# Gated graph message passing with binned scatter, summation and output layers

A Trainium2 kernel in Tile, and a series of changes to it. Each change is traced through the code, then its result is given.

The main loop walks `seq`, groups of four 128-edge tiles, and runs each group through staggered stages: a filter network on TensorE and ScalarE, a one-hot gather of rows of h, a product on VectorE, and a scatter by SWDGE into DRAM buffers with `CAP[k]` rows per bin of 128 nodes. Supergroups form epochs that rotate over three buffers, and the sums of one epoch run while the next one is scattered. In some groups, called paired, edges of the second two tiles are placed beside edges of the first two that fall in the same bin, and the leftover rows travel with a later host group. `tc.manual_schedule` keeps the code order on TensorE, VectorE, ScalarE and the sync engine, and Tile adds the semaphores and the waits for slots. Checks collected in `bad` lead to a slower general path under `tc.If(flag > 0)`.

## The inputs

The reference program's inputs, by name, type and shape:

~~~text
x: float32 [12500, 128]
src: int32 [400000]
dst: int32 [400000]
edge_attr_20: float32 [400000, 20]
edge_weight: float32 [400000]
L0_gnn_W_in2f: float32 [128, 128]
L0_gnn_W_f1: float32 [128, 20]
L0_gnn_b_f1: float32 [128]
L0_gnn_W_f2: float32 [128, 128]
L0_gnn_b_f2: float32 [128]
L0_gnn_W_o1: float32 [128, 128]
L0_gnn_b_o1: float32 [128]
L0_gnn_W_o2: float32 [128, 128]
L0_gnn_b_o2: float32 [128]
~~~

## The kernel

This version passes the check below. Parts that the changes do not touch are left out, as marked.

~~~python
import math
from contextlib import ExitStack
import concourse.bass as bass
import concourse.tile as tile
from concourse import mybir
from concourse._compat import with_exitstack
from concourse.masks import make_identity
F32 = mybir.dt.float32
BF = mybir.dt.bfloat16
I32 = mybir.dt.int32
F16 = mybir.dt.float16
U8 = mybir.dt.uint8
AF = mybir.ActivationFunctionType
ALU = mybir.AluOpType
AX = mybir.AxisListType
ET = mybir.EngineType
PSUM = bass.MemoryType.PSUM
P = 128
EPS = 1e-5
ALPHA, MU = 0.01, 2.5
ZS = MU * (1.0 - ALPHA) * math.sqrt(2.0)
GC = (1.0 - ALPHA) / ZS
LIN = ALPHA / GC
SUP = 8
GRP = 4
WIN = 42
PARTS = (56, 56, 56, 56, 46, 36, 36, 26, 16, 7)
EVERY = 4
WIDER = 0.17
SENT_LAST = 2
BUFS = 3
SIGMA = 5.8
ROW = P + 1
BIG = 2047.0
ZP = 128
ROUND = 12582912.0
NOBIN_ROW = float(1 << 17)
# ... lines 38 to 57 left out
):
    nc = tc.nc
    N, D = x.shape
    R, E = f_t.shape
    NT = E // P
    assert D == P and E % P == 0
    NB = (N + P - 1) // P
    LASTB = N - (NB - 1) * P
    def chunks(total, step):
        return [(a, min(step, total - a)) for a in range(0, total, step)]
    def bin_rows(t, b, n):
        return t[b * P:(b + n) * P, :].rearrange("(b p) f -> p b f", p=P)
    sups = chunks(NT, SUP)
    NS = len(sups)
    PER = SUP // GRP
    NG = (NT + GRP - 1) // GRP
    eps_of, left = [], NS
    for n in PARTS:
        n = min(n, left)
        if n:
            eps_of.append((NS - left, n))
# ... lines 79 to 81 left out
    EPOCHS = len(eps_of)
    CAP, ZMIN = [], []
    for a, n in eps_of:
        paired = n if 0 < len(CAP) < len(eps_of) - SENT_LAST else 0
        mean = (n + WIDER * paired / EVERY) * SUP * P * P / N
        dev = SIGMA * math.sqrt((n + 2 * WIDER * paired / EVERY) * SUP * P * P / N)
        CAP.append(math.ceil((mean + dev) / P) * P)
        ZMIN.append(max(0, math.floor((n * SUP * P * P / N - dev) / ZP) * ZP) if len(ZMIN) < BUFS else 0)
    assert all(c <= CAP[k % BUFS] for k, c in enumerate(CAP)) and (EPOCHS - 1) // BUFS < GRP
    Q = [c // P for c in CAP]
    ROWS = 2 * max(Q)
    SPAN = [ROWS // q for q in Q]
    assert all(NB * c + P < NOBIN_ROW and c < BIG - 1 for c in CAP)
    const = ctx.enter_context(tc.tile_pool(name="const", bufs=1))
    dram = ctx.enter_context(tc.tile_pool(name="dram", bufs=1, space=bass.MemoryType.DRAM))
    h_dram = dram.tile([N + P, 3 * D], BF, name="h_dram")
    rel_dram = dram.tile([1, E], U8, name="rel_dram")
    SPILL = P + int(BIG) + max(CAP)
    stores = [dram.tile([NB * CAP[k] + SPILL, ROW], F32, name=f"buf{k}") for k in range(min(BUFS, EPOCHS))]
    bufs = [stores[k % BUFS][0:NB * CAP[k], :] for k in range(EPOCHS)]
    wide = [stores[k % BUFS][0:NB * CAP[k] + SPILL, :] for k in range(EPOCHS)]
    tab = dram.tile([N + P, D], F32, name="tab")
    NEWS = 20
    BATCH = 6
    STACK = 6 * R
    w_parts = dram.tile([2 * (STACK + 3), P], BF, name="w_parts")
    f_parts = dram.tile([STACK * (NS - NEWS), SUP * P], BF, name="f_parts")
    ident = const.tile([P, P], F32, name="ident")
    eps = const.tile([P, 1], F32, name="eps")
    nc.vector.memset(eps, EPS)
    ones1 = const.tile([1, P], F32, name="ones1")
    pcol = const.tile([P, 1], F32, name="pcol")
    nc.gpsimd.iota(pcol, pattern=[[0, 1]], base=0, channel_multiplier=1,
                   allow_small_or_imprecise_dtypes=True)
    prow = const.tile([P, 1], F32, name="prow")
    late = const.tile([P, 1], F32, name="late")
    nrow = const.tile([P, 1], F32, name="nrow")
    pneg = const.tile([P, 1], F32, name="pneg")
    def rows_in_thirds():
        nc.vector.tensor_scalar(prow, pcol, float(WIN), -float(WIN), op0=ALU.is_ge, op1=ALU.mult)
        nc.vector.tensor_add(prow, prow, pcol)
        nc.vector.tensor_scalar(late, pcol, float(2 * WIN), -float(WIN), op0=ALU.is_ge, op1=ALU.mult)
        nc.vector.tensor_add(prow, prow, late)
        nc.vector.tensor_scalar(nrow, prow, -1.0, None, op0=ALU.mult)
    irow = const.tile([P, P], F32, name="irow")
# ... lines 127 to 129 left out
    tri = const.tile([P, P], F16, name="tri")
    lift = const.tile([P, P], F32, name="lift")
    ones_h = const.tile([P, P], F16, name="ones_h")
    rest_h = const.tile([P, P], F16, name="rest_h")
    none = const.tile([P, NB], F16, name="none")
# ... lines 135 to 144 left out
    onesb = const.tile([P, P], F32, name="onesb")
    CH = 4 * P
    NC = (NT + CH - 1) // CH
    bad = const.tile([P, 5 + 2 * EPOCHS], F32, name="bad")
    lh = const.tile([P, 2, NC], F32, name="lh")
    EARLY = eps_of[-SENT_LAST][0]
    kept_tile = EARLY * SUP
    ix_kept = const.tile([P, NT - kept_tile], I32, name="ix_kept")
    kept_rows = dram.tile([P, NT - kept_tile, ROW], F32, name="kept_rows")
    hi_f = const.tile([P, NT], F32, name="hi_f")
    lo_w = const.tile([P, NT + NT % 2], BF, name="lo_b")
    lo_b = lo_w[:, 0:NT]
    w_sb = const.tile([P, NT], F32, name="w_sb")
    base_i = const.tile([1, NG], I32, name="base_i")
    agg = const.tile([P, NB * P], F32, name="agg")
    w_in = const.tile([P, P], F32, name="w_in")
    w_f1 = const.tile([P, P], F32, name="w_f1")
    w_f2 = const.tile([P, P], F32, name="w_f2")
    b2 = const.tile([P, 1], F32, name="b2")
    b1 = const.tile([P, 1], F32, name="b1")
    bz = const.tile([P, 1], F32, name="bz")
    mark = const.tile([P, GRP], F32, name="mark")
    w_o1 = const.tile([P, P], F32, name="w_o1")
    w_o2 = const.tile([P, P], F32, name="w_o2")
    bo2 = const.tile([P, P], F32, name="bo2")
    w1s = const.tile([P, P], BF, name="w1s")
    wls = const.tile([P, P], BF, name="wls")
    tri2 = const.tile([P, P], F16, name="tri2")
    both2 = const.tile([P, P], F16, name="both2")
    shift = const.tile([P, 1], F32, name="shift")
    spot = const.tile([P, 2], F32, name="spot")
    drow = const.tile([P, EPOCHS], F32, name="drow")
    CB = 2
    zero = const.tile([ZP, CB * max(c - z for c, z in zip(CAP[:BUFS], ZMIN)) * ROW // ZP], F32, name="zero")
    cleans = [(b, n) for b, n in chunks(NB - 1, CB)] + [(NB - 1, 1)]
    def clear(k, c, engine):
        b, n = cleans[c]
        if b == NB - 1:
            m = CAP[k] * ROW // ZP
            rows = bufs[k][b * CAP[k]:(b + 1) * CAP[k], :].rearrange("(p s) r -> p (s r)", p=ZP)
            for o, w in chunks(m, zero.shape[1]):
                engine.dma_start(rows[:, o:o + w], zero[:, :w])
            return None
        m = (CAP[k] - ZMIN[k]) * ROW // ZP
        rows = bufs[k][b * CAP[k]:(b + n) * CAP[k], :].rearrange("(b c) r -> b c r", c=CAP[k])[:, ZMIN[k]:, :]
        return engine.dma_start(rows.rearrange("b (p s) r -> p b (s r)", p=ZP),
                                zero[:, :n * m].rearrange("p (b m) -> p b m", b=n))
    HEAD = 4
    BY = 50
    x_sb = agg.rearrange("p (b d) -> p b d", d=D)
    mv = const.tile([P, NB, 2], F32, name="mv")
    rstd = const.tile([P, NB], F32, name="rstd")
    down = const.tile([P, NB], F32, name="down")
    def stats(pool, b):
        st = pool.tile([P, 6], F32, name="st")
# ... lines 200 to 216 left out
        def cut():
            nc.scalar.activation(xt[:, :n], kept[0][:, :n], AF.Relu)
# ... lines 219 to 249 left out
    def with_bias(unit, xr, engine):
        b, n, rows = unit
        engine.tensor_add(xr[:rows, :n], xr[:rows, :n], bo2[:rows].unsqueeze(1).to_broadcast([rows, n, P]))
    def half(unit, po, ge):
        w = width(unit)
        nc.tensor.matmul(po[:, :w], w_o1, agg[:, unit[0] * P:unit[0] * P + w], start=True, stop=True)
        nc.scalar.activation(ge[:, :w], po[:, :w], AF.Gelu, scale=ZS / LIN, bias=bz)
    def bent(unit, po, ge, sm):
        w = width(unit)
        nc.vector.tensor_add(sm[:, :w], po[:, :w], ge[:, :w])
# ... lines 260 to 270 left out
    with tc.tile_pool(name="ld", bufs=4) as ld, \
            tc.tile_pool(name="edge", bufs=2) as edge, \
            tc.tile_pool(name="cnt", bufs=3) as cnt, \
            tc.tile_pool(name="msg", bufs=6) as msg, \
            tc.tile_pool(name="row", bufs=4) as rowp, \
            tc.tile_pool(name="ps1", bufs=1, space=PSUM) as ps1, \
            tc.manual_schedule(engines={ET.PE, ET.DVE, ET.Activation, ET.SP}):
        marks = ps1.tile([P, GRP * P], F32, name="irow_ps")
        irow_ps = marks[:, 0:P]
        NF = 3
        fbufs = [ld.tile([P, SUP * P], F32, name=f"f{i}", bufs=1) for i in range(NF)]
        def fill(i, engine):
            engine.memset(fbufs[i], 1.0)
        FEW = 10 * SUP
        def parts_tile():
            return edge.tile([P, GRP, 3, D], BF, name="hs")
# ... lines 287 to 289 left out
        def bank(name):
            banks.append(banks.pop(0))
            return ps1.tile([P, GRP, P], F32, name=banks[-1])
# ... lines 293 to 299 left out
        def head_of(c):
            a, n = c * CH, min(CH, NT - c * CH)
            s0, m = a // GRP, (n + GRP - 1) // GRP
            rw = rowp.tile([P, ROWS, ROW], F32, name="rw").rearrange("p q r -> p (q r)")
# ... lines 304 to 345 left out
            def bounded():
                most = edge.tile([1, 1], F32, name="most")
# ... lines 348 to 358 left out
        front = rowp.tile([P, ROWS, P], F32, name="se", bufs=2)
        ds, ss = front[:, 0, :FEW].bitcast(I32), front[:, 1, :FEW].bitcast(I32)
        dsf, ssf = front[:, 2, :FEW], front[:, 3, :FEW]
        h_first = const.tile([P, 1, 3, D], BF, name="h_first")
# ... lines 363 to 376 left out
        spare = const.tile([P, 2], F32, name="spare")
# ... lines 378 to 399 left out
        def last_loads():
            nc.sync.dma_start(bo2, b_o2.to_broadcast([P, P]))
        groups = [(t0 + a, g) for t0, nt in sups for a, g in chunks(nt, GRP)]
        flow, rest_of = [], list(range(EARLY, NS))
        start, gap = eps_of[1][0], (eps_of[5][0] - eps_of[1][0]) // (NS - EARLY)
        for s in range(EARLY):
            flow.append(s)
            if s >= start and (s - start) % gap == gap - 1 and rest_of:
                flow.append(rest_of.pop(0))
        flow += rest_of
        place_of = {s: i for i, s in enumerate(flow)}
        seq = [s * PER + i for s in flow for i in range(PER) if s * PER + i < NG]
        def at(p):
            return seq[p] if p < len(seq) else NG
        def sup_at(p):
            return flow[p] if p < len(flow) else NS
        epoch = [k for k, (a, n) in enumerate(eps_of) for _ in range(n)]
        first = {a * PER: k for k, (a, n) in enumerate(eps_of)}
        loaded, onehot, bins_of, slots, hidden, taken = {}, {}, {}, {}, {}, {}
        paired, host, wanting, since_pair = {}, {}, [], 0
        met = h_first.rearrange("p b k d -> p (b k d)").bitcast(F16)
        ends_of = [(a + n) * PER - 1 for a, n in eps_of]
        for p, g in enumerate(seq):
            if g // PER >= EARLY:
                continue
            since_pair += 1
            if wanting and p >= wanting[0][0] + 5:
                host[g] = wanting.pop(0)[1]
                assert epoch[g // PER] == epoch[host[g] // PER]
            elif since_pair >= EVERY and epoch[g // PER] and g + 10 < ends_of[epoch[g // PER]]:
                paired[g] = len(paired)
                wanting.append((p, g))
                since_pair = 0
        assert not wanting and 2 * len(paired) <= met.shape[1]
        def load(s):
            if s >= NS:
                return
            t0, nt = sups[s]
            e0, n = t0 * P, nt * P
            if place_of[s] >= NEWS:
                i = place_of[s] - NEWS
                whole = fbufs[(NEWS + i // 2) % NF].bitcast(BF)
                if i % 2 == 0 and i < 2 * NF:
                    nc.vector.memset(whole[96:P, :], 1.0)
                fb = whole[:, i % 2 * SUP * P:(i % 2 + 1) * SUP * P]
                r0 = (s - NEWS) * STACK
                nc.sync.dma_start(fb[0:STACK, :n], f_parts[r0:r0 + STACK, :n])
                loaded[s] = (fb,)
                targets(s)
                return
            fb = fbufs[place_of[s] % NF]
            if s > 0:
                nc.sync.dma_start(fb[0:R, :n], f_t[:, e0:e0 + n])
            loaded[s] = (fb,)
            if s > 2:
                targets(s)
        def targets(s):
            t0, nt = sups[s]
            e0, n = t0 * P, nt * P
            rb = ld.tile([P, SUP * P], U8, name="rbc", bufs=3)
# ... lines 460 to 465 left out
        def window(s):
            hw = ld.tile([P, PER, D], BF, name="hw")
# ... lines 468 to 473 left out
        def pick_part(g):
            if g >= NG:
                return
            s, i = divmod(g, PER)
            if i == 0:
                onehot[s] = edge.tile([P, SUP * P], BF, name="oh", bufs=3)
            o, n = i * GRP * P, groups[g][1] * P
            oh = onehot[s][:, o:o + n]
            nc.scalar.activation(oh, loaded[s][1][:, o:o + n], AF.Abs, bias=pneg if s < FEW // SUP else nrow)
            nc.scalar.activation(oh, oh, AF.Relu, scale=-1.0, bias=onesb[:, 0:1])
        last = {}
        begins = {}
        def s_of(g):
            return g // PER
        def tiles_of(k):
            g = eps_of[k][0] * PER
            return sum(groups[i][1] for i in range(g, min(g + eps_of[k][1] * PER, NG)))
        def bins(g):
            if g >= NG:
                return
            t, n = groups[g]
            kept = s_of(g) >= EARLY
            so = cnt.tile([P, GRP + (not kept), NB], F16, name="so_kept" if kept else "so", bufs=2 if kept else 3)
            if g in first:
                k = first[g]
                m = FEW if g == 0 else tiles_of(k)
                if s_of(g) < EARLY:
                    begins[k] = (t, cnt.tile([P, max(n for _, n in eps_of) * SUP], F32, name="hic", bufs=2))
                else:
                    begins[k] = (t, cnt.tile([P, eps_of[k][1] * SUP], F32, name=f"hic{k}", bufs=1))
                nc.vector.tensor_scalar(begins[k][1][:, :m], hi_f[:, t:t + m], float(CAP[k]), -BIG, op0=ALU.mult, op1=ALU.add)
                last[k] = none
            k = epoch[s_of(g)]
            before = last[k]
            for j in range(n):
                since = before if j == 0 else so[:, j - 1]
                if g in paired and j % 2 == 0:
                    since = none
                nc.vector.scalar_tensor_tensor(so[:, j], irow_ps[:, :NB], hi_f[:, t + j:t + j + 1],
                                               since, op0=ALU.is_equal, op1=ALU.add)
            last[k] = so[:, n - 1]
            if g in paired:
                last[k] = so[:, GRP]
                nc.vector.scalar_tensor_tensor(so[:, GRP], so[:, 1], 2.0, before, op0=ALU.mult, op1=ALU.add)
            if g in host:
                last[k] = so[:, GRP]
                if row_of.get("k") != k:
                    row_of["k"] = k
                    nc.vector.tensor_scalar(bin_row, irow_ps[:, :NB], float(CAP[k]), -BIG, op0=ALU.mult, op1=ALU.add)
                nc.vector.scalar_tensor_tensor(so[:, GRP], bin_row, left_of[host[g]][1], so[:, GRP - 1],
                                               op0=ALU.is_equal, op1=ALU.add)
            bins_of[g] = (before, so, last[k])
        bin_row, row_of = rstd, {}
        counts = {}
        def count(g):
# ... lines 529 to 532 left out
            pc = ps1.tile([P, GRP * P], F32, name="pc")[:, :(GRP + 1) * NB].rearrange("p (j b) -> p j b", b=NB)
# ... lines 534 to 544 left out
            if g + 1 == BY:
                pt = ps1.tile([P, GRP * P], F32, name="ph")[:, :NB]
                nc.tensor.matmul(pt, ones_h, after, start=True, stop=True)
                mm = cnt.tile([P, 2], F32, name="mm")
                nc.vector.tensor_reduce(mm[:, 0:1], pt[:, :NB - 1], op=ALU.max, axis=AX.X)
                nc.vector.tensor_scalar(bad[:, 3:4], mm[:, 0:1], float(ZMIN[0]), None, op0=ALU.is_gt)
            if g + 1 in first or g + 1 == NG:
                k = epoch[g // PER]
                pt = ps1.tile([P, GRP, P], F32, name="ph")[:, 0, :NB]
                nc.tensor.matmul(pt, ones_h, after, start=True, stop=True)
                mm = cnt.tile([P, 2], F32, name="mm")
# ... lines 556 to 560 left out
        def read(g):
            if g >= NG:
                return
            n = groups[g][1] + (g in host)
            sl = cnt.tile([P, GRP + 1], F32, name="sl")
            pc = counts.pop(g)
            nc.vector.tensor_reduce(sl[:, :n], pc[:, :n], op=ALU.max, axis=AX.X)
            slots[g] = sl
        def number(g):
            if g >= NG:
                return
            (t, n), k = groups[g], epoch[g // PER]
            t0, hic = begins[k]
            if s_of(g) < EARLY:
                ix = cnt.tile([P, GRP + 1], I32, name="ix", bufs=8)
            else:
                ix = ix_kept[:, t - kept_tile:t - kept_tile + n]
            sl = slots.pop(g)
            taken[g] = ix
            if g in paired:
                key = cnt.tile([P, GRP], F32, name="key")
                nc.vector.scalar_tensor_tensor(key, sl[:, :n], BIG + CAP[k] - 2, hic[:, t - t0:t - t0 + n],
                                               op0=ALU.min, op1=ALU.add)
                keys_of[g] = key
                return
            nc.vector.scalar_tensor_tensor(ix[:, :n], sl[:, :n], BIG + CAP[k] - 1, hic[:, t - t0:t - t0 + n],
                                           op0=ALU.min, op1=ALU.add)
            if g in host:
                nc.vector.scalar_tensor_tensor(ix[:, GRP:], sl[:, GRP:], BIG + CAP[k] - 1, left_of[host[g]][1],
                                               op0=ALU.min, op1=ALU.add)
        keys_of, left_of, matched, apart_of = {}, {}, {}, {}
        def spread_keys(g):
            kt = ps1.tile([P, GRP * P], F32, name="pt")
            for j in range(2):
                nc.tensor.transpose(kt[:, j * P:(j + 1) * P], keys_of[g][:, j:j + 1].to_broadcast([P, P]), ident)
            matched[g] = kt
        def match(g):
            kt, key = matched[g], keys_of.pop(g)
            pp = edge.tile([P, 6 * P], F32, name="mt", bufs=2)
            o = 2 * paired[g]
            for i in range(2):
                nc.vector.scalar_tensor_tensor(pp[:, i * 2 * P:(i + 1) * 2 * P].rearrange("p (j e) -> p j e", j=2),
                                               kt[:, :2 * P].rearrange("p (j e) -> p j e", j=2), key[:, 2 + i:3 + i],
                                               onesb.unsqueeze(1).to_broadcast([P, 2, P]),
                                               op0=ALU.is_equal, op1=ALU.mult, accum_out=met[:, o + i:o + i + 1])
            matched[g] = (kt, pp)
        def rank_left(g):
            kt, i = matched[g][0], 2 * paired[g]
            at_ = kt[:, 2 * P:2 * P + 2]
            nc.tensor.matmul(at_, tri, met[:, i:i + 2], start=True, stop=False, skip_group_check=True)
            nc.tensor.matmul(at_[:, 1:2], ones_h, met[:, i:i + 1], start=False, stop=True, skip_group_check=True)
        def place_left(g):
            kt, pp = matched[g]
            at_ = cnt.tile([P, 2], F32, name="at")
            nc.vector.tensor_tensor(at_, spot, kt[:, 2 * P:2 * P + 2], op=ALU.subtract)
            nc.vector.tensor_tensor(pp[:, 4 * P:].rearrange("p (j e) -> p j e", j=2),
                                    irow_ps.unsqueeze(1).to_broadcast([P, 2, P]),
                                    at_.unsqueeze(2).to_broadcast([P, 2, P]), op=ALU.is_equal)
        left_at = {}
        def number_left(g):
            (po, at_), k = left_at.pop(g), epoch[s_of(g)]
            nc.vector.tensor_scalar(at_, po, NOBIN_ROW, drow[:, k:k + 1], op0=ALU.add, op1=ALU.min)
        def permute(g):
            pp, cd = matched.pop(g)[1], apart_of.pop(g)
            po = ps1.tile([P, GRP * P], F32, name="pt")
            for j in range(3):
                w = ROW + 1 if j == 2 else ROW
                for i in range(2):
                    o = (4 + i if j == 2 else 2 * i + j) * P
                    nc.tensor.matmul(po[:, j * (ROW + 1):j * (ROW + 1) + w], pp[:, o:o + P], cd[:, i, :w],
                                     start=(i == 0), stop=(i == 1))
            matched[g] = po
        def take_pairs(g):
            po, ms, k = matched.pop(g), mixed[g], epoch[s_of(g)]
            lt = cnt.tile([P, ROW + 1], F32, name="lt", bufs=2)
            at_ = cnt.tile([P, 1], F32, name="lat")
            o = 2 * (ROW + 1)
            left_at[g] = (lt[:, ROW:], at_)
            nc.scalar.activation(ms[:, 1::2, :], po[:, :o].rearrange("p (j r) -> p j r", j=2)[:, :, 0:ROW], AF.Copy)
            nc.scalar.activation(lt, po[:, o:o + ROW + 1], AF.Copy)
            left_of[g] = (lt[:, :ROW], at_)
        units_of = {}
        def new(g):
            return place_of[s_of(g)] >= NEWS
        def by_edge(g):
            return new(g) and s_of(g) < EARLY
        def hide(g):
# ... lines 648 to 651 left out
            pu = ps1.tile([P, GRP * P], F32, name=pu_names[0])
# ... lines 653 to 655 left out
        def bend(g):
# ... lines 657 to 659 left out
            ge = edge.tile([P, GRP * P], F32, name="ge")
            nc.scalar.activation(ge[:, :n], units_of[g][:, :n], AF.Gelu, scale=ZS)
            hidden[g] = ge
        def smooth(g):
# ... lines 664 to 669 left out
            sm = edge.tile([P, GRP * P], F32, name="sm", bufs=3)
# ... lines 671 to 674 left out
        def gather(g):
            if g >= NG:
                return
            n = groups[g][1] * P
            o = g % PER * GRP * P
            oh, hw = onehot[g // PER], loaded[g // PER][2]
            ph = ps1.tile([P, GRP * P], F32, name="ph")
            if by_edge(g):
                for j in range(groups[g][1]):
                    a = o + j * P
                    nc.tensor.matmul(ph[:, j * P:(j + 1) * P], oh[:3 * WIN, a:a + P], hw[:3 * WIN, g % PER, :],
                                     start=True, stop=True)
                rows_of[g] = ph
                return
            if g // PER < FEW // SUP:
                for q in range(3):
                    nc.tensor.matmul(ph[:, :n], hw[:, q * D:(q + 1) * D], oh[:, o:o + n], start=(q == 0), stop=(q == 2))
            else:
                nc.tensor.matmul(ph[:, :n], hw[:3 * WIN, g % PER, :], oh[:3 * WIN, o:o + n], start=True, stop=True)
            rows_of[g] = ph
        def take(g):
            if g >= NG:
                return
            n = groups[g][1] * P
            hg = edge.tile([P, GRP * P], F32, name="hg")
            if by_edge(g):
                t = groups[g][0]
                for j in range(groups[g][1]):
                    nc.scalar.activation(hg[:, j * P:(j + 1) * P], rows_of[g][:, j * P:(j + 1) * P], AF.Copy,
                                         scale=w_sb[:, t + j:t + j + 1])
                rows_of[g] = hg
                return
            nc.scalar.activation(hg[:, :n], rows_of[g][:, :n], AF.Copy)
            rows_of[g] = hg
        pws = {}
        def weigh(g):
            if g >= NG:
                return
            n = groups[g][1] * P
            pw = ps1.tile([P, GRP * P], F32, name="pw")
            pws[g] = pw
            if not new(g):
                nc.tensor.matmul(pw[:, :n], w_f2, hidden.pop(g)[:, :n], start=True, stop=True)
                return
            ge, fb, o = hidden.pop(g), loaded[g // PER][0], g % PER * GRP * P
            if not by_edge(g):
                nc.tensor.matmul(pw[:, :n], w_f2, ge[:, :n], start=True, stop=False)
                nc.tensor.matmul(pw[:, :n], wls, fb[:, o:o + n], start=False, stop=True)
                return
            for a in range(0, n, P):
                nc.tensor.matmul(pw[:, a:a + P], ge[:, a:a + P], w_f2, start=True, stop=False)
                nc.tensor.matmul(pw[:, a:a + P], fb[:, o + a:o + a + P], wls, start=False, stop=True)
        mixed = {}
        def mix(g):
            if g >= NG:
                return
            n = groups[g][1] * P
            if by_edge(g):
                t, n = groups[g]
                ms = msg.tile([P, GRP, ROW], F32, name="ms")
                pw, hg = pws.pop(g), rows_of.pop(g)
                if g in paired:
                    k = epoch[s_of(g)]
                    m, t0, hic = k // BUFS, *begins[k]
                    cd = msg.tile([P, 2, ROW + 1], F32, name="cd", bufs=2)
                    pw, hg = [v.rearrange("p (j f) -> p j f", f=P) for v in (pw, hg)]
                    nc.scalar.activation(taken[g][:, :2], keys_of[g][:, :2], AF.Copy)
                    nc.vector.tensor_tensor(cd[:, :, 0:P], pw[:, 2:], hg[:, 2:], op=ALU.mult)
                    nc.vector.tensor_tensor(ms[:, 0::2, 0:P], pw[:, :2], hg[:, :2], op=ALU.mult)
                    for to, a in ((cd, t + 2), (ms[:, 0::2], t)):
                        if m:
                            nc.scalar.activation(to[:, :, P], lo_b[:, a:a + 2], AF.Identity, bias=mark[:, m:m + 1])
                        else:
                            nc.scalar.activation(to[:, :, P], lo_b[:, a:a + 2], AF.Copy)
                    nc.scalar.activation(cd[:, :, P + 1], hic[:, t + 2 - t0:t + 4 - t0], AF.Identity, bias=shift)
                    apart_of[g] = cd
                    mixed[g] = ms
                    return
                nc.vector.tensor_tensor(ms[:, :n, 0:P], pw.rearrange("p (j f) -> p j f", f=P)[:, :n],
                                        hg.rearrange("p (j f) -> p j f", f=P)[:, :n], op=ALU.mult)
                places_in(g, ms)
                mixed[g] = ms
                return
            mt = edge.tile([P, 6 * P], F32, name="mt", bufs=2)[:, :GRP * P]
            if new(g):
                nc.vector.tensor_tensor(mt[:, :n], pws.pop(g)[:, :n], rows_of.pop(g)[:, :n], op=ALU.mult)
                mixed[g] = mt
                return
            nc.vector.scalar_tensor_tensor(mt[:, :n], pws.pop(g)[:, :n], b2, rows_of.pop(g)[:, :n],
                                           op0=ALU.add, op1=ALU.mult)
            mixed[g] = mt
        def turn(g):
            if by_edge(g):
                return
            n = groups[g][1]
            pt = ps1.tile([P, GRP, P], F32, name="pt")
            mt = mixed.pop(g)
            for j in range(n):
                if s_of(g) < EARLY:
                    nc.tensor.transpose(pt[:, j, :], mt[:, j * P:(j + 1) * P], ident)
                else:
                    nc.tensor.matmul(pt[:, j, :], mt[:, j * P:(j + 1) * P], w_o1, start=True, stop=True)
            mixed[g] = pt
        def send(g):
            if by_edge(g):
                scatter(g, mixed.pop(g))
                return
            t, n = groups[g]
            ms = msg.tile([P, GRP, ROW], F32, name="ms")
            places_in(g, ms)
            pt = mixed.pop(g)
            for j in range(n):
                nc.scalar.activation(ms[:, j, 0:P], pt[:, j], AF.Copy, scale=w_sb[:, t + j:t + j + 1])
            if s_of(g) >= EARLY:
                nc.scalar.dma_start(kept_rows[:, t - kept_tile:t - kept_tile + n, :], ms[:, :n, :])
                return
            scatter(g, ms)
# ... lines 792 to 829 left out
        def fetch(k, c):
# ... lines 831 to 834 left out
            rw = rowp.tile([P, ROWS, ROW], F32, name="rw")
# ... lines 836 to 838 left out
        def choose(k, c):
# ... lines 840 to 843 left out
            se = rowp.tile([P, ROWS, P], F32, name="se", bufs=2)
# ... lines 845 to 850 left out
        def add(k, b, q):
            g = b % GRP
            c, i = b // SPAN[k], b % SPAN[k]
            if q == 0 and g == 0:
                pgs[0] = bank("pg") if pu_names == ["pu"] else ps1.tile([P, GRP, P], F32, name="pg0")
# ... lines 856 to 877 left out
        def fold():
            dst = plain.pop(0)
            w = dst.shape[1]
            po = ps1.tile([P, GRP * P], F32, name=("pu", "ph")[len(folded) % 2])
# ... lines 882 to 885 left out
        AHEAD = 4
        def begin(k):
            for c in order_of[k][:AHEAD]:
                fetch(k, c)
        def parts(upto):
            nonlocal done
            from_here = done
            while done < upto:
                b, q = work[done]
                full = len(pu_names) > 1 and b % GRP == 0 and q == 0
                if full and from_here < done < upto < len(work) and upto - done <= GRP:
                    return
                add(summing, b, q)
                done += 1
        LANDED = 7
# ... lines 901 to 908 left out
        LEFT = 24
# ... lines 910 to 924 left out
        def single_bank(name):
            return ps1.tile([P, GRP, P], F32, name=name)
        onehot[0] = edge.tile([P, SUP * P], BF, name="oh", bufs=3)
        loaded[0] = (fbufs[0], None, h_first.rearrange("p b k d -> p (b k d)"))
        pu, pw, ph, pt = [ps1.tile([P, GRP * P], F32, name=name) for name in ("pu", "pw", "ph", "pt")]
        ge, hg = [edge.tile([P, GRP * P], F32, name=name) for name in ("ge", "hg")]
        sm = edge.tile([P, GRP * P], F32, name="sm", bufs=3)
        mt = edge.tile([P, 6 * P], F32, name="mt", bufs=2)[:, :GRP * P]
        ms = msg.tile([P, GRP, ROW], F32, name="ms")
        few = edge.tile([FEW, P], U8, name="few", bufs=1)
        rw = rowp.tile([P, ROWS, ROW], F32, name="rw")
# ... lines 936 to 1036 left out
        rw = rowp.tile([P, ROWS, ROW], F32, name="rw")
# ... lines 1038 to 1068 left out
        def rows_unit(b, n):
            rw = rowp.tile([P, ROWS, ROW], F32, name="rw")
            four = [rw[:, j * GRP:(j + 1) * GRP, 0:P] for j in range(3)]
            return dict(enumerate(rows_of_h(b, n, *four, parts_tile(), bank)))
        PIECE = 12
# ... lines 1074 to 1098 left out
        COUNT = len(steps)
        taken_steps = slot = 0
        def step():
            nonlocal taken_steps, slot, apart_by
            if opening:
                apart_by += 1
                if apart_by % 2 == 0:
                    opening.pop(0)()
                return
            slot += 1
            while taken_steps < COUNT and taken_steps * 3 * (eps_of[0][1] * PER - 22) < slot * COUNT:
                steps[taken_steps]()
                taken_steps += 1
        lo = hi = 0
        def chores(g):
# ... lines 1114 to 1148 left out
            if i >= sums_at:
                upto = len(work) - (LEFT if k == EPOCHS - 1 else spilled(k - 1))
                lo = upto * (i - sums_at) // (ng - sums_at)
                hi = upto * (i + 1 - sums_at) // (ng - sums_at)
            return k
        def stacked_weights():
            W = rowp.tile([P, ROWS, P], F32, name="se", bufs=2).rearrange("p q r -> p (q r)")
# ... lines 1156 to 1162 left out
            def for_pairs():
                nc.vector.scalar_tensor_tensor(tri2, irow_ps, pcol, tri, op0=ALU.is_gt, op1=ALU.add)
                nc.vector.tensor_scalar(both2, tri2, -1.0, 2.0, op0=ALU.mult, op1=ALU.add)
                nc.vector.memset(shift, -NOBIN_ROW)
                for i in range(2):
                    nc.vector.tensor_scalar(spot[:, i:i + 1], pcol, float(i * P), None, op0=ALU.add)
                for k in range(EPOCHS):
                    nc.vector.tensor_scalar(drow[:, k:k + 1], pcol, float(NB * CAP[k]), None, op0=ALU.add)
            def rows_of_one():
                nc.sync.dma_start(b2r, b_f2)
                nc.vector.tensor_scalar(unit_row, irow[0:1, :], float(R), None, op0=ALU.is_equal)
                nc.vector.memset(w1s, 0.0)
                nc.vector.memset(wls, 0.0)
# ... lines 1176 to 1179 left out
            def joined():
                ps = bank("pb")
                nc.tensor.matmul(ps[:, 0, :], w1t, w_f2, start=True, stop=False)
                nc.tensor.matmul(ps[:, 0, :], unit_row, b2r, start=False, stop=True)
                nc.scalar.activation(lin, ps[:, 0, :], AF.Copy)
            def first_cut(i):
# ... lines 1186 to 1199 left out
        HALF = SUP * P // 2
        def splitting(s0, c, h, early_one):
# ... lines 1202 to 1205 left out
            def asked():
                if early_one:
                    W = rowp.tile([P, ROWS, P], F32, name="se", bufs=2).rearrange("p q r -> p (q r)")
                    box["f"], flat = W[:, 0:HALF], W[:, HALF:HALF + 3 * HALF // 2].bitcast(BF)
                else:
                    box["f"] = edge.tile([P, GRP * P], F32, name="sm", bufs=3)
# ... lines 1212 to 1239 left out
        SPACE = 5
# ... lines 1241 to 1250 left out
        SOON, SLACK, AHEAD_FROM = 10, 40, 44
        for p in range(len(seq)):
            g = seq[p]
            s = g // PER
            if p == (FEW // SUP - 3) * PER:
                assert not opening
            if p % PER == 0:
                load(sup_at(p // PER + 3))
            if s < EARLY:
                k = chores(g)
            else:
                lo = hi = done
            if SOON < p < SLACK:
                turn(at(p))
                send(at(p))
            if p >= SLACK:
                if by_edge(g) and g not in paired:
                    send(g)
                if p > SLACK and not by_edge(at(p - 1)):
                    turn(at(p - 1))
                    send(at(p - 1))
            for f in todo.pop(p, []):
                f()
# ... lines 1274 to 1276 left out
            if at(p + 1) in paired:
                spread_keys(at(p + 1))
            if p <= AHEAD_FROM:
                gather(at(p + 1))
                take(at(p + 1))
            parts(lo + (hi - lo) // 2)
            mix(at(p + 1))
            if g in paired:
                permute(g)
                take_pairs(g)
                send(g)
            if at(p + 1) in paired:
                match(at(p + 1))
            if p >= AHEAD_FROM:
                gather(at(p + 2))
                take(at(p + 2))
            if p == 0:
                turn(at(1))
                send(at(1))
            if p >= SOON:
                step()
            if p <= AHEAD_FROM:
                hide(at(p + 2))
                bend(at(p + 2))
# ... lines 1301 to 1305 left out
            count(at(p + 2))
            if p <= AHEAD_FROM:
                smooth(at(p + 2))
            if 0 < p < SOON:
                turn(at(p + 1))
                send(at(p + 1))
                if p == 1:
                    pick_part(at(3))
            if p == AHEAD_FROM:
                hide(at(p + 3))
                bend(at(p + 3))
            if p == eps_of[1][0] * PER:
                assert taken_steps == COUNT
                pu_names[:] = ["pg1", "pu"]
            pick_part(at(p + 3 - (p == 0)))
            if p > SLACK and at(p - 1) in paired:
                number_left(at(p - 1))
            bins(at(p + 3))
            if at(p + 1) in paired:
                rank_left(at(p + 1))
            read(at(p + 2))
            if at(p + 1) in paired:
                place_left(at(p + 1))
            parts(hi)
            step()
            assert k == 0 or taken_steps == COUNT
        assert not todo and by_edge(seq[-1])
        pu_names[:] = ["pu"]
        wanted = units
        def homes():
# ... lines 1336 to 1342 left out
            for name in ("hg", "mt", "sm", "hg", "mt", "sm"):
                wide_one = edge.tile([P, (6 if name == "mt" else GRP) * P], F32, name=name, bufs=3 if name == "sm" else 2)
# ... lines 1345 to 1356 left out
        def refill(g):
            if g < NG:
                t, n = groups[g]
                back[g] = msg.tile([P, GRP, ROW], F32, name="ms")
                nc.sync.dma_start(back[g][:, :n, :], kept_rows[:, t - kept_tile:t - kept_tile + n, :])
        few_met = ps1.tile([P, GRP * P], F32, name="pc")[:, :2 * len(paired)]
        nc.tensor.matmul(few_met, ones_h, met[:, :2 * len(paired)], start=True, stop=True)
        sums = mv.rearrange("p b s -> p (b s)")[:, :len(paired)]
        nc.vector.tensor_reduce(sums, few_met.rearrange("p (g i) -> p g i", i=2), op=ALU.add, axis=AX.X)
        least_met = const.tile([P, 1], F32, name="least_met")
        nc.vector.tensor_reduce(least_met, sums, op=ALU.min, axis=AX.X)
        i = 4 + 2 * EPOCHS
        nc.vector.tensor_scalar(bad[:, i:i + 1], least_met, float(P), None, op0=ALU.is_lt)
        ends = const.tile([P, 2], F32, name="ends")
        nc.vector.tensor_reduce(ends[:, 0:1], lh[:, 0], op=ALU.min, axis=AX.X)
        nc.vector.tensor_reduce(ends[:, 1:2], lh[:, 1], op=ALU.max, axis=AX.X)
        nc.vector.tensor_scalar(bad[:, 0:1], ends[:, 0:1], 0.0, None, op0=ALU.is_lt)
        nc.vector.tensor_scalar(bad[:, 1:2], ends[:, 1:2], float(WIN - 1), None, op0=ALU.is_gt)
        bs = const.tile([P, 1], F32, name="bs")
        nc.vector.tensor_reduce(bs, bad, op=ALU.add, axis=AX.X)
        pn = ps1.tile([P, GRP * P], F32, name="pc")[:, 0:1]
        nc.tensor.matmul(pn, onesb, bs, start=True, stop=True)
        nbad = const.tile([P, 1], I32, name="nbad")
        nc.vector.tensor_copy(nbad, pn)
        g1 = EARLY * PER
        for g in range(g1, g1 + 4):
            refill(g)
# ... lines 1384 to 1398 left out
        def third(name, i, shape):
            if i % 3 == 0:
                latest[name] = rowp.tile(shape, F32, name=name, **({"bufs": 2} if name == "se" else {}))
# ... lines 1402 to 1415 left out
        def summed_up(i):
            n, rw, se = units[i][1], thirds["rw"].pop(i), thirds["se"].pop(i)
            pg = ps1.tile([P, GRP, P], F32, name=("pg0", "pg1")[i % 2])
# ... lines 1419 to 1422 left out
        def bend_unit(i):
            w = width(units[i])
            ge = edge.tile([P, GRP * P], F32, name="ge")
            nc.scalar.activation(ge[:, :w], part_of(units[i]), AF.Gelu, scale=ZS / LIN, bias=bz)
            sm = bent_of[i] = edge.tile([P, SUP * P], BF, name="oh", bufs=3).bitcast(F32)
            engine = nc.gpsimd if units[i][1] == GRP else nc.vector
            engine.tensor_add(sm[:, :w], part_of(units[i]), ge[:, :w])
        def rest_unit(i):
            if 0 <= i < len(units):
                out_of[i] = ps1.tile([P, GRP, P], F32, name=("pu", "ph", "pw", "pt")[i % 4])
                rest(units[i], bent_of.pop(i), out_of[i])
        def store_unit(i):
# ... lines 1435 to 1438 left out
            ys = msg.tile([P, GRP, ROW], F32, name="ms")[:, :, 0:P]
# ... lines 1440 to 1466 left out
    with tc.If(flag > 0):
        with tc.tile_pool(name="gl", bufs=1) as gl, tc.tile_pool(name="gps", bufs=1, space=PSUM) as gps:
            zt = gl.tile([P, D], F32, name="zt")
# ... lines 1470 to 1472 left out
            b2row = gl.tile([1, P], F32, name="b2row")
            nc.scalar.dma_start(b2row, b_f2)
            drop = gl.tile([P, 1], F32, name="drop")
            nc.vector.tensor_scalar(drop, pcol, float(N), None, op0=ALU.add)
            before = gl.tile([P, P], F32, name="before")
            nc.vector.tensor_scalar(before, irow, pcol, None, op0=ALU.is_lt)
            fb = gl.tile([R + 1, P], F32, name="gfb")
            nc.vector.memset(fb, 1.0)
            with tc.For_i(0, NT, 1) as t:
                nc.scalar.dma_start(fb[0:R, :], f_t[:, bass.ds(t * P, P)])
                sc_i = gl.tile([P, 1], I32, name="sc_i")
                nc.scalar.dma_start(sc_i, src_col[:, bass.ds(t, 1)])
                dc_i = gl.tile([P, 1], I32, name="dc_i")
                nc.scalar.dma_start(dc_i, dst_col[:, bass.ds(t, 1)])
                wc = gl.tile([P, 1], F32, name="wc")
                nc.scalar.dma_start(wc, w_col[:, bass.ds(t, 1)])
                h3 = gl.tile([P, 3 * D], BF, name="gh3")
# ... lines 1490 to 1492 left out
                hg = gl.tile([P, D], F32, name="ghg")
                nc.vector.tensor_add(hg, h3[:, 0:D], h3[:, D:2 * D])
                nc.vector.tensor_add(hg, hg, h3[:, 2 * D:3 * D])
                sc = gl.tile([P, 1], F32, name="gsc")
                nc.vector.tensor_copy(sc, sc_i)
                dg = gl.tile([P, P], F32, name="dg")
                nc.vector.tensor_scalar(dg, ident, sc, None, op0=ALU.mult)
                pr = gps.tile([P, P], F32, name="pr")
                nc.tensor.matmul(pr, onesb, dg, start=True, stop=True)
                sel = gl.tile([P, P], F32, name="gsel")
                nc.vector.tensor_scalar(sel, pr, sc, wc, op0=ALU.is_equal, op1=ALU.mult)
                dup = gl.tile([P, 1], F32, name="dup")
                junk = gl.tile([P, P], F32, name="junk")
                nc.vector.scalar_tensor_tensor(junk, pr, sc, before, op0=ALU.is_equal,
                                               op1=ALU.mult, accum_out=dup)
                pu = gps.tile([P, P], F32, name="gpu")
                nc.tensor.matmul(pu, w_f1[:R + 1, :], fb, start=True, stop=True)
                ge = gl.tile([P, P], F32, name="gge")
                nc.scalar.activation(ge, pu, AF.Gelu, scale=ZS)
                sm = gl.tile([P, P], F32, name="gsm")
                nc.vector.scalar_tensor_tensor(sm, pu, LIN, ge, op0=ALU.mult, op1=ALU.add)
                pw = gps.tile([P, P], F32, name="gpw")
                nc.tensor.matmul(pw, ones1[:, :P], b2row, start=True, stop=False)
                nc.tensor.matmul(pw, sm, w_f2, start=False, stop=True)
                ms = gl.tile([P, P], F32, name="gms")
                nc.vector.tensor_mul(ms, pw, hg)
                pa = gps.tile([P, P], F32, name="gpa")
                nc.tensor.matmul(pa, sel, ms, start=True, stop=True)
                su = gl.tile([P, P], F32, name="gsu")
                nc.vector.tensor_copy(su, pa)
                df = gl.tile([P, 1], F32, name="df")
                nc.vector.tensor_sub(df, drop, sc)
                nc.vector.scalar_tensor_tensor(df, dup, 1.0, df, op0=ALU.min, op1=ALU.mult)
                ix = gl.tile([P, 1], I32, name="gix")
# ... lines 1527 to 1530 left out
            for b, n in chunks(NB, GRP):
                pt = gps.tile([P, GRP * P], F32, name="gpt")
                w = min(N, (b + n) * P) - b * P
                for j in range(n):
                    rows = min(P, N - (b + j) * P)
                    at = gl.tile([P, P], F32, name="gat")
# ... lines 1537 to 1539 left out
        with tc.tile_pool(name="gfin", bufs=1) as fin, tc.tile_pool(name="gfps", bufs=1, space=PSUM) as fps:
            for unit in units:
                xr, ys = fin.tile([P, GRP, P], F32, name="xr"), fin.tile([P, GRP, P], F32, name="ys")
                ge, sm = fin.tile([P, GRP * P], F32, name="fge"), fin.tile([P, GRP * P], F32, name="fsm")
                po, py = fps.tile([P, GRP * P], F32, name="gpo"), fps.tile([P, GRP, P], F32, name="gpy")
# ... lines 1545 to 1553 left out
    def columns(v):
        return np.ascontiguousarray(v.reshape(-1, P).T)
    def transposed(v):
        return np.ascontiguousarray(v.T)
# ... lines 1558 to 1575 left out
def kernel(**inputs):
# ... lines 1577 to 1580 left out
    args = [nc.dram_tensor(k, v.shape, mybir.dt.from_np(v.dtype), kind="ExternalInput").ap()
            for k, v in arrays.items()]
    args.append(nc.dram_tensor("out_0", arrays["in_x"].shape, F32, kind="ExternalOutput").ap())
# ... lines 1584 to 1588 left out
~~~

## The check

Each version is built for the chip and then run in the instruction-level simulator with its race detector on. The run must end, and the outputs must be finite and agree with the reference within bounds. A version can fail by a data race (a PSUM bank conflict among them), a semaphore race, a deadlock, NaN or inf, wrong values, a read of memory that it has not written, or a refusal by the build. The simulator fills memory that was never written with NaN and refuses most reads of bytes that still belong to an earlier tile. Tile gives a tile its slot at its first write; tiles of one tag take their slots in the order in which the code first writes them, while other ready work may be reordered; a deadlock over slots is found when the kernel is built.

## Change 1, to the kernel above

This one passes the check and is taken as given; some later changes start from it.

~~~diff
--- before.py
+++ after.py
@@ -91,15 +91,16 @@
     Q = [c // P for c in CAP]
     ROWS = 2 * max(Q)
     SPAN = [ROWS // q for q in Q]
-    assert all(NB * c + P < NOBIN_ROW and c < BIG - 1 for c in CAP)
+    assert all(NB * c + P + max(CAP) + 2 * int(BIG) < NOBIN_ROW and c < BIG - 1 for c in CAP)
     const = ctx.enter_context(tc.tile_pool(name="const", bufs=1))
     dram = ctx.enter_context(tc.tile_pool(name="dram", bufs=1, space=bass.MemoryType.DRAM))
     h_dram = dram.tile([N + P, 3 * D], BF, name="h_dram")
     rel_dram = dram.tile([1, E], U8, name="rel_dram")
     SPILL = P + int(BIG) + max(CAP)
-    stores = [dram.tile([NB * CAP[k] + SPILL, ROW], F32, name=f"buf{k}") for k in range(min(BUFS, EPOCHS))]
+    SPILLS = 2
+    stores = [dram.tile([NB * CAP[k] + SPILLS * SPILL, ROW], F32, name=f"buf{k}") for k in range(min(BUFS, EPOCHS))]
     bufs = [stores[k % BUFS][0:NB * CAP[k], :] for k in range(EPOCHS)]
-    wide = [stores[k % BUFS][0:NB * CAP[k] + SPILL, :] for k in range(EPOCHS)]
+    wide = [stores[k % BUFS][0:NB * CAP[k] + SPILLS * SPILL, :] for k in range(EPOCHS)]
     tab = dram.tile([N + P, D], F32, name="tab")
     NEWS = 20
     BATCH = 6
~~~

## Change 2, on top of change 1

~~~diff
--- before.py
+++ after.py
@@ -174,7 +174,7 @@
     both2 = const.tile([P, P], F16, name="both2")
     shift = const.tile([P, 1], F32, name="shift")
     spot = const.tile([P, 2], F32, name="spot")
-    drow = const.tile([P, EPOCHS], F32, name="drow")
+    drow = const.tile([P, SPILLS * EPOCHS], F32, name="drow")
     CB = 2
     zero = const.tile([ZP, CB * max(c - z for c, z in zip(CAP[:BUFS], ZMIN)) * ROW // ZP], F32, name="zero")
     cleans = [(b, n) for b, n in chunks(NB - 1, CB)] + [(NB - 1, 1)]
@@ -427,7 +427,7 @@
             if wanting and p >= wanting[0][0] + 5:
                 host[g] = wanting.pop(0)[1]
                 assert epoch[g // PER] == epoch[host[g] // PER]
-            elif since_pair >= EVERY and epoch[g // PER] and g + 10 < ends_of[epoch[g // PER]]:
+            elif since_pair >= EVERY and epoch[g // PER] and seq[p - 1] // PER < EARLY and g + 10 < ends_of[epoch[g // PER]]:
                 paired[g] = len(paired)
                 wanting.append((p, g))
                 since_pair = 0
@@ -619,8 +619,8 @@
                                     at_.unsqueeze(2).to_broadcast([P, 2, P]), op=ALU.is_equal)
         left_at = {}
         def number_left(g):
-            (po, at_), k = left_at.pop(g), epoch[s_of(g)]
-            nc.vector.tensor_scalar(at_, po, NOBIN_ROW, drow[:, k:k + 1], op0=ALU.add, op1=ALU.min)
+            (po, at_), i = left_at.pop(g), SPILLS * epoch[s_of(g)] + paired[g] % SPILLS
+            nc.vector.tensor_scalar(at_, po, NOBIN_ROW, drow[:, i:i + 1], op0=ALU.add, op1=ALU.min)
         def permute(g):
             pp, cd = matched.pop(g)[1], apart_of.pop(g)
             po = ps1.tile([P, GRP * P], F32, name="pt")
@@ -1167,8 +1167,9 @@
                 nc.vector.memset(shift, -NOBIN_ROW)
                 for i in range(2):
                     nc.vector.tensor_scalar(spot[:, i:i + 1], pcol, float(i * P), None, op0=ALU.add)
-                for k in range(EPOCHS):
-                    nc.vector.tensor_scalar(drow[:, k:k + 1], pcol, float(NB * CAP[k]), None, op0=ALU.add)
+                for i in range(SPILLS * EPOCHS):
+                    past = NB * CAP[i // SPILLS] + i % SPILLS * SPILL
+                    nc.vector.tensor_scalar(drow[:, i:i + 1], pcol, float(past), None, op0=ALU.add)
             def rows_of_one():
                 nc.sync.dma_start(b2r, b_f2)
                 nc.vector.tensor_scalar(unit_row, irow[0:1, :], float(R), None, op0=ALU.is_equal)
@@ -1267,6 +1268,8 @@
             if p >= SLACK:
                 if by_edge(g) and g not in paired:
                     send(g)
+                if at(p - 1) in paired:
+                    send(at(p - 1))
                 if p > SLACK and not by_edge(at(p - 1)):
                     turn(at(p - 1))
                     send(at(p - 1))
@@ -1275,17 +1278,15 @@
             step()
             number(at(p + 1))
             weigh(at(p + 1))
-            if at(p + 1) in paired:
-                spread_keys(at(p + 1))
             if p <= AHEAD_FROM:
                 gather(at(p + 1))
                 take(at(p + 1))
             parts(lo + (hi - lo) // 2)
+            if at(p + 1) in paired:
+                spread_keys(at(p + 1))
             mix(at(p + 1))
             if g in paired:
                 permute(g)
-                take_pairs(g)
-                send(g)
             if at(p + 1) in paired:
                 match(at(p + 1))
             if p >= AHEAD_FROM:
@@ -1318,16 +1319,19 @@
             if p == eps_of[1][0] * PER:
                 assert taken_steps == COUNT
                 pu_names[:] = ["pg1", "pu"]
-            pick_part(at(p + 3 - (p == 0)))
+            pick_part(at(p + 3 - (p == 0) + (p > AHEAD_FROM)))
+            if p == AHEAD_FROM:
+                pick_part(at(p + 4))
+            if g in paired:
+                take_pairs(g)
             if p > SLACK and at(p - 1) in paired:
                 number_left(at(p - 1))
             bins(at(p + 3))
+            read(at(p + 2))
+            parts(hi)
             if at(p + 1) in paired:
                 rank_left(at(p + 1))
-            read(at(p + 2))
-            if at(p + 1) in paired:
                 place_left(at(p + 1))
-            parts(hi)
             step()
             assert k == 0 or taken_steps == COUNT
         assert not todo and by_edge(seq[-1])
~~~

The change alternates leftover rows between two spill areas through `drow`, restricts which groups are paired, and moves `send`, `spread_keys`, `take_pairs`, `rank_left` and `pick_part` within the loop. Two things are to be checked: whether each `pt` tile keeps its contents until `place_left` or `take_pairs` has read it, and whether every paired group's `mixed` tile and indices stay intact until its one `send` in the following pass.

`ps1` gives `pt` one slot. For a pair at position P, pass P - 1 runs `spread_keys`, `match`, `rank_left` and `place_left` in that order; pass P runs `permute`, then `take_pairs`. `turn` takes the same tag at the head of a pass, for a group that is not `by_edge`. `seq[p - 1] // PER < EARLY` excludes such a group at P - 1, so no `turn` falls between `place_left` and `permute`, and `EVERY = 4` excludes a neighbouring `spread_keys`. The `start=True` in `rank_left` clears bits and not data, as the Trainium skill states under "PSUM — Partial Sum Buffer". Each tile keeps its contents until read.

Pairs need an epoch above 0, so P is at least 112, past `SLACK` and `NEWS`, and the group is `by_edge`. Pass P skips it through `g not in paired`; pass P + 1 reaches `send(at(p - 1))`, and the next branch demands `not by_edge(at(p - 1))`. `take_pairs` has filled `ms[:, 1::2, :]` in pass P. By that send, at most group P + 1 has taken another `ms` or `ix` tile, against 6 and 8 slots, so no slot runs short, and Tile's waits for slots keep rows and indices intact.

Verdict: it passes the check.

Result: the version passed the check.

## Change 3, to the kernel above

~~~diff
--- before.py
+++ after.py
@@ -423,7 +423,7 @@
             if g // PER >= EARLY:
                 continue
             since_pair += 1
-            if wanting and p >= wanting[0][0] + 5:
+            if wanting and p >= wanting[0][0] + 4:
                 host[g] = wanting.pop(0)[1]
                 assert epoch[g // PER] == epoch[host[g] // PER]
             elif since_pair >= EVERY and epoch[g // PER] and g + 10 < ends_of[epoch[g // PER]]:
~~~

The change lets a group host a paired group's leftover rows four positions after that group instead of five. Two things are to be checked: whether `number_left` has written the `lat` tile in `left_of` before `bins` of the host reads it, and whether the resulting sequence of pairs and hosts keeps each `lt` tile in its slot until the host's scatter has read it.

`take_pairs` of a pair at position P runs in pass P and enters the pair in `left_of` and `left_at`. Pass P + 1 calls `number_left(at(p - 1))`, which writes `lat` on VectorE, and directly afterwards `bins(at(p + 3))`, which is position P + 4. That is the nearest possible host. VectorE keeps code order here, and Tile adds the semaphore that the Trainium skill, under "VectorE: DVE Perf Modes", names among the remedies for a stale read after a write on that engine. The host's `number` comes two passes later still. `lat` is written first.

`since_pair` counts early groups, and the fourth one after P stands at P + 4 or later. The host branch is the `if` and pairing the `elif`, so that group or an earlier one hosts, and the next pair starts after it. Undisturbed, pairs stand at 0, 5, 10 and hosts at 4, 9. `lt` has 2 slots: the pair at 10 needs the slot of the pair at 0, whose host was sent in pass 4. Hosts are at least five positions apart, `g + 10` keeps host and pair in one epoch, and fewer pairs fit `met`.

Verdict: it passes the check.

Result: the version passed the check.

## Change 4, on top of change 2

~~~diff
--- before.py
+++ after.py
@@ -1268,8 +1268,6 @@
             if p >= SLACK:
                 if by_edge(g) and g not in paired:
                     send(g)
-                if at(p - 1) in paired:
-                    send(at(p - 1))
                 if p > SLACK and not by_edge(at(p - 1)):
                     turn(at(p - 1))
                     send(at(p - 1))
@@ -1278,6 +1276,8 @@
             step()
             number(at(p + 1))
             weigh(at(p + 1))
+            if at(p + 1) in paired:
+                spread_keys(at(p + 1))
             if p <= AHEAD_FROM:
                 gather(at(p + 1))
                 take(at(p + 1))
~~~

The change removes the `send(at(p - 1))` call for paired groups and adds a `spread_keys(at(p + 1))` call after `weigh`, beside the one after `parts`. Two things are to be checked: whether every paired group's `mixed` rows still reach `scatter` exactly once, and whether the `pt` tile that `match` and `rank_left` use is the one last written, with its slot free for each `spread_keys` call.

`send` ends a pair with `scatter(g, mixed.pop(g))`, and a second call would raise a KeyError, so in the version it starts from the removed line was a pair's only send. A pair has an epoch above 0: its position is at least 112, past `SLACK` and `NEWS`, and it is `by_edge`. The calls left in that branch demand `g not in paired` or `not by_edge(at(p - 1))`. No paired group reaches `scatter`.

`bins` still sets the running count to twice `so[:, 1]` plus `before`, so later groups are numbered past the slots reserved for the pair. `clear` zeroes a bin, except the last, only from `ZMIN[k]`. `count` fits `5 * NB` columns into 512, so N is at most 13,056, and 56 supergroups give a `ZMIN[1]` of at least 384. Pairs begin in epoch 1, the first use of `buf1`; reserved rows below `ZMIN[1]` still hold the simulator's NaN when they are fetched for the sums.

The doubled `spread_keys` is harmless. `matched[g]` is overwritten, so the first `pt` tile has no reader, and `keys_of` is popped only in `match`, which uses the second tile.

Verdict: it produces NaN or inf.

Result: the version produced NaN or inf.

~~~text
NonfiniteError: buf1_63 has 23736 nan elements, 11.979166666666668%
~~~

## Change 5, on top of change 2

~~~diff
--- before.py
+++ after.py
@@ -1167,9 +1167,8 @@
                 nc.vector.memset(shift, -NOBIN_ROW)
                 for i in range(2):
                     nc.vector.tensor_scalar(spot[:, i:i + 1], pcol, float(i * P), None, op0=ALU.add)
-                for i in range(SPILLS * EPOCHS):
-                    past = NB * CAP[i // SPILLS] + i % SPILLS * SPILL
-                    nc.vector.tensor_scalar(drow[:, i:i + 1], pcol, float(past), None, op0=ALU.add)
+                for k in range(EPOCHS):
+                    nc.vector.tensor_scalar(drow[:, k:k + 1], pcol, float(NB * CAP[k]), None, op0=ALU.add)
             def rows_of_one():
                 nc.sync.dma_start(b2r, b_f2)
                 nc.vector.tensor_scalar(unit_row, irow[0:1, :], float(R), None, op0=ALU.is_equal)
~~~

The change fills `drow` with one column per epoch, at `NB * CAP[k]`, in place of one column per epoch and spill area. Two things are to be checked: whether every `drow` column that `number_left` selects has been written before it is read, and whether the column selected by `SPILLS * epoch[s_of(g)] + paired[g] % SPILLS` holds a row past the bins of that group's own epoch.

`drow` is allocated with `SPILLS * EPOCHS` columns, and the new loop `for k in range(EPOCHS)` is what fills it. With the ten entries of `PARTS` that is columns 0 to 9 out of 20. `number_left` selects `SPILLS * epoch[s_of(g)] + paired[g] % SPILLS`. Epochs 1 to 4 select columns 2 to 9, which are written. Epoch 5 selects 10 or 11. It lies before `EARLY`, the start of epoch 8, and its 36 supergroups make 72 groups, so `g + 10 < ends_of[...]` admits pairs there. One pass after the first of them, the `nc.vector.tensor_scalar` in `number_left` takes a `drow` column as its scalar that no instruction has written, and the simulator refuses the read.

Some written columns also hold the wrong rows. Epoch 2 uses columns 4 and 5, which hold `NB * CAP[4]` and `NB * CAP[5]`. `count` limits NB to 102, so 56 supergroups against 36 put at least 128 rows between `CAP[2]` and `CAP[5]`, and empty leftover rows numbered from column 5 fall inside epoch 2's bins. Wrong values would show when the outputs are compared; the unwritten column stops the run in epoch 5, before that.

Verdict: it reads memory that it has not written, or goes out of bounds.

Result: the version read memory that it had not written, or went out of bounds.

~~~text
RuntimeError: Attempt to read data for sbuf tensor drow_115 (id: 45) accessed memory that's uninitialized
~~~

## Change 6, on top of change 1

~~~diff
--- before.py
+++ after.py
@@ -24,8 +24,8 @@
 SUP = 8
 GRP = 4
 WIN = 42
-PARTS = (56, 56, 56, 56, 46, 36, 36, 26, 16, 7)
-EVERY = 4
+PARTS = (59, 55, 55, 55, 45, 45, 35, 19, 16, 7)
+EVERY = 3
 WIDER = 0.17
 SENT_LAST = 2
 BUFS = 3
@@ -91,7 +91,7 @@
     Q = [c // P for c in CAP]
     ROWS = 2 * max(Q)
     SPAN = [ROWS // q for q in Q]
-    assert all(NB * c + P + max(CAP) + 2 * int(BIG) < NOBIN_ROW and c < BIG - 1 for c in CAP)
+    assert all(NB * c + P < NOBIN_ROW and c < BIG - 1 for c in CAP)
     const = ctx.enter_context(tc.tile_pool(name="const", bufs=1))
     dram = ctx.enter_context(tc.tile_pool(name="dram", bufs=1, space=bass.MemoryType.DRAM))
     h_dram = dram.tile([N + P, 3 * D], BF, name="h_dram")
@@ -174,7 +174,7 @@
     both2 = const.tile([P, P], F16, name="both2")
     shift = const.tile([P, 1], F32, name="shift")
     spot = const.tile([P, 2], F32, name="spot")
-    drow = const.tile([P, EPOCHS], F32, name="drow")
+    drow = const.tile([P, SPILLS * EPOCHS], F32, name="drow")
     CB = 2
     zero = const.tile([ZP, CB * max(c - z for c, z in zip(CAP[:BUFS], ZMIN)) * ROW // ZP], F32, name="zero")
     cleans = [(b, n) for b, n in chunks(NB - 1, CB)] + [(NB - 1, 1)]
@@ -418,20 +418,23 @@
         first = {a * PER: k for k, (a, n) in enumerate(eps_of)}
         loaded, onehot, bins_of, slots, hidden, taken = {}, {}, {}, {}, {}, {}
         paired, host, wanting, since_pair = {}, {}, [], 0
-        met = h_first.rearrange("p b k d -> p (b k d)").bitcast(F16)
+        met_in = [h_first.rearrange("p b k d -> p (b k d)").bitcast(F16), down.bitcast(F16)]
+        in_first = met_in[0].shape[1] // 2
+        def met_of(i):
+            return met_in[i // in_first][:, 2 * (i % in_first):2 * (i % in_first) + 2]
         ends_of = [(a + n) * PER - 1 for a, n in eps_of]
         for p, g in enumerate(seq):
             if g // PER >= EARLY:
                 continue
             since_pair += 1
-            if wanting and p >= wanting[0][0] + 5:
+            if wanting and p >= wanting[0][0] + 4:
                 host[g] = wanting.pop(0)[1]
                 assert epoch[g // PER] == epoch[host[g] // PER]
             elif since_pair >= EVERY and epoch[g // PER] and g + 10 < ends_of[epoch[g // PER]]:
                 paired[g] = len(paired)
                 wanting.append((p, g))
                 since_pair = 0
-        assert not wanting and 2 * len(paired) <= met.shape[1]
+        assert not wanting and 2 * len(paired) <= sum(m.shape[1] for m in met_in)
         def load(s):
             if s >= NS:
                 return
@@ -598,18 +601,18 @@
         def match(g):
             kt, key = matched[g], keys_of.pop(g)
             pp = edge.tile([P, 6 * P], F32, name="mt", bufs=2)
-            o = 2 * paired[g]
+            met = met_of(paired[g])
             for i in range(2):
                 nc.vector.scalar_tensor_tensor(pp[:, i * 2 * P:(i + 1) * 2 * P].rearrange("p (j e) -> p j e", j=2),
                                                kt[:, :2 * P].rearrange("p (j e) -> p j e", j=2), key[:, 2 + i:3 + i],
                                                onesb.unsqueeze(1).to_broadcast([P, 2, P]),
-                                               op0=ALU.is_equal, op1=ALU.mult, accum_out=met[:, o + i:o + i + 1])
+                                               op0=ALU.is_equal, op1=ALU.mult, accum_out=met[:, i:i + 1])
             matched[g] = (kt, pp)
         def rank_left(g):
-            kt, i = matched[g][0], 2 * paired[g]
+            kt, met = matched[g][0], met_of(paired[g])
             at_ = kt[:, 2 * P:2 * P + 2]
-            nc.tensor.matmul(at_, tri, met[:, i:i + 2], start=True, stop=False, skip_group_check=True)
-            nc.tensor.matmul(at_[:, 1:2], ones_h, met[:, i:i + 1], start=False, stop=True, skip_group_check=True)
+            nc.tensor.matmul(at_, tri, met, start=True, stop=False, skip_group_check=True)
+            nc.tensor.matmul(at_[:, 1:2], ones_h, met[:, 0:1], start=False, stop=True, skip_group_check=True)
         def place_left(g):
             kt, pp = matched[g]
             at_ = cnt.tile([P, 2], F32, name="at")
@@ -619,8 +622,8 @@
                                     at_.unsqueeze(2).to_broadcast([P, 2, P]), op=ALU.is_equal)
         left_at = {}
         def number_left(g):
-            (po, at_), k = left_at.pop(g), epoch[s_of(g)]
-            nc.vector.tensor_scalar(at_, po, NOBIN_ROW, drow[:, k:k + 1], op0=ALU.add, op1=ALU.min)
+            (po, at_), i = left_at.pop(g), SPILLS * epoch[s_of(g)] + paired[g] % SPILLS
+            nc.vector.tensor_scalar(at_, po, NOBIN_ROW, drow[:, i:i + 1], op0=ALU.add, op1=ALU.min)
         def permute(g):
             pp, cd = matched.pop(g)[1], apart_of.pop(g)
             po = ps1.tile([P, GRP * P], F32, name="pt")
@@ -1167,8 +1170,9 @@
                 nc.vector.memset(shift, -NOBIN_ROW)
                 for i in range(2):
                     nc.vector.tensor_scalar(spot[:, i:i + 1], pcol, float(i * P), None, op0=ALU.add)
-                for k in range(EPOCHS):
-                    nc.vector.tensor_scalar(drow[:, k:k + 1], pcol, float(NB * CAP[k]), None, op0=ALU.add)
+                for i in range(SPILLS * EPOCHS):
+                    past = NB * CAP[i // SPILLS] + i % SPILLS * SPILL
+                    nc.vector.tensor_scalar(drow[:, i:i + 1], pcol, float(past), None, op0=ALU.add)
             def rows_of_one():
                 nc.sync.dma_start(b2r, b_f2)
                 nc.vector.tensor_scalar(unit_row, irow[0:1, :], float(R), None, op0=ALU.is_equal)
@@ -1361,7 +1365,9 @@
                 back[g] = msg.tile([P, GRP, ROW], F32, name="ms")
                 nc.sync.dma_start(back[g][:, :n, :], kept_rows[:, t - kept_tile:t - kept_tile + n, :])
         few_met = ps1.tile([P, GRP * P], F32, name="pc")[:, :2 * len(paired)]
-        nc.tensor.matmul(few_met, ones_h, met[:, :2 * len(paired)], start=True, stop=True)
+        for i, n in chunks(len(paired), in_first):
+            nc.tensor.matmul(few_met[:, 2 * i:2 * (i + n)], ones_h, met_in[i // in_first][:, :2 * n], start=True, stop=True,
+                             skip_group_check=True)
         sums = mv.rearrange("p b s -> p (b s)")[:, :len(paired)]
         nc.vector.tensor_reduce(sums, few_met.rearrange("p (g i) -> p g i", i=2), op=ALU.add, axis=AX.X)
         least_met = const.tile([P, 1], F32, name="least_met")
~~~

The change resizes `PARTS`, sets `EVERY` to 3, hosts leftovers after four positions, alternates two spill areas through `drow`, extends match counts into `down`, and restores the shorter `NOBIN_ROW` assertion. Two things are to be checked: whether scatters that use the same spill area are ordered against each other, and whether each paired group's `lat` and `lt` tiles are written before its host reads them and kept until then.

`paired[g] = len(paired)` numbers the pairs in the order in which `take_pairs` writes their `lt` tiles. `lt` has `bufs=2`, so pair n + 2 takes the slot of pair n, and its ScalarE write waits until the host's scatter of pair n is complete. The scatter for pair n + 2 reads that new tile, so it follows. A full DMA count means that the data has landed, as the Trainium skill says under "DMA: Bandwidth & Descriptors". `paired[g] % SPILLS` gives n and n + 2 one area, so writes to an area are ordered. Pairs n and n + 1 use areas SPILL apart, 2,175 + `max(CAP)` rows, while a row lies at most 2,173 + `CAP[k]` past its area's start. `count` limits NB to 102, which keeps `NB * CAP[k]` under 91,000 and every `drow` entry below `NOBIN_ROW`.

`take_pairs` runs in pass P, and `number_left` in pass P + 1 before `bins(at(p + 3))`, the nearest host at P + 4. A host comes at most four early groups after its pair, the second next pair at least six. Each `lt` and `lat` is written before its host reads it, and kept. With `EVERY` at 3 and the bound `g + 10`, epochs 1 to 7 admit at most 182 pairs, so the 192 of `in_first` hold every match count and `down` stays untouched.

Verdict: it passes the check.

Result: the version passed the check.
